# Softmax denominators of the second-half query quads: all key tiles, diagonal ones included, summed on GpSimd ahead of one ones-matmul per head

A Trainium2 kernel in raw Bass, reviewed for correctness before it was run.

## The reference

~~~python
import numpy as np
import jax
import jax.numpy as jnp
def _softmax(x, axis=-1):
    return jax.nn.softmax(x, axis=axis)
def _gelu(x):
    return jax.nn.gelu(x, approximate=True)
def _silu(x):
    return jax.nn.silu(x)
def _sigmoid(x):
    return jax.nn.sigmoid(x)
def _layernorm(x, axis=-1, eps=1e-05):
    m = jnp.mean(x, axis=axis, keepdims=True)
    v = jnp.var(x, axis=axis, keepdims=True)
    return (x - m) / jnp.sqrt(v + eps)
def _scatter_add(tgt, idx, src, axis=0):
    return tgt.at[idx].add(src)
def _segment_sum(src, seg, n):
    return jax.ops.segment_sum(src, seg, n)
kernel_name = 'mk_macaron_d1_jaxref_r8_b58ce0'
def setup_inputs(seed: int=0):
    np.random.seed(seed)
    _w = jnp.asarray
    def _L0_attn_setup():
        import jax, jax.numpy as jnp
        import numpy as np
        D_MODEL, N_HEADS, N_KV, HEAD_DIM, D_LAT = (128, 8, 2, 128, 32)
        N_REP = N_HEADS // N_KV
        B, T = (2, 256)
        key = jax.random.key(seed)
        ks = jax.random.split(key, 8)
        s = lambda fan_in: 1.0 / np.sqrt(fan_in)
        return {'x': jax.random.normal(ks[0], (B, T, D_MODEL), jnp.float32), 'wq': jax.random.normal(ks[1], (D_MODEL, N_HEADS * HEAD_DIM), jnp.float32) * s(D_MODEL), 'wk_down': jax.random.normal(ks[2], (D_MODEL, N_KV * D_LAT), jnp.float32) * s(D_MODEL), 'wv_down': jax.random.normal(ks[3], (D_MODEL, N_KV * D_LAT), jnp.float32) * s(D_MODEL), 'wk_up': jax.random.normal(ks[4], (D_LAT, HEAD_DIM), jnp.float32) * s(D_LAT), 'wv_up': jax.random.normal(ks[5], (D_LAT, HEAD_DIM), jnp.float32) * s(D_LAT), 'wo': jax.random.normal(ks[6], (N_HEADS * HEAD_DIM, D_MODEL), jnp.float32) * s(N_HEADS * HEAD_DIM)}
    _L0_attn_in = _L0_attn_setup()
    def _L0_ffn_setup():
        import jax, jax.numpy as jnp
        import numpy as np
        TOP_K = 2
        EPS = 1e-10
        key = jax.random.key(seed)
        k1, k2, k3, k4 = jax.random.split(key, 4)
        B, S, H, E = (4, 256, 128, 8)
        tokens = jax.random.normal(k1, (B, S, H), dtype=jnp.float32)
        router_w = jax.random.normal(k2, (E, H), dtype=jnp.float32) * (1.0 / np.sqrt(H))
        router_b = jax.random.normal(k3, (E,), dtype=jnp.float32) * 0.01
        expert_weights = jax.random.normal(k4, (E, H, H), dtype=jnp.float32) * (1.0 / np.sqrt(H))
        return {'tokens': tokens, 'router_w': router_w, 'router_b': router_b, 'expert_weights': expert_weights}
    _L0_ffn_in = _L0_ffn_setup()
    _d = {'L0_attn_x': _L0_attn_in['x'], 'L0_attn_wq': _L0_attn_in['wq'], 'L0_attn_wk_down': _L0_attn_in['wk_down'], 'L0_attn_wv_down': _L0_attn_in['wv_down'], 'L0_attn_wk_up': _L0_attn_in['wk_up'], 'L0_attn_wv_up': _L0_attn_in['wv_up'], 'L0_attn_wo': _L0_attn_in['wo'], 'L0_ffn_router_w': _L0_ffn_in['router_w'], 'L0_ffn_router_b': _L0_ffn_in['router_b'], 'L0_ffn_expert_weights': _L0_ffn_in['expert_weights']}
    _x0 = _d['L0_attn_x']
    _d['L0_attn_x'] = jax.random.normal(jax.random.fold_in(jax.random.key(seed), 1), (4, 1024, 128), dtype=_x0.dtype)
    del _x0
    return _d
def reference(L0_attn_x, L0_attn_wq, L0_attn_wk_down, L0_attn_wv_down, L0_attn_wk_up, L0_attn_wv_up, L0_attn_wo, L0_ffn_router_w, L0_ffn_router_b, L0_ffn_expert_weights):
    def _L0_attn_ref(x, wq, wk_down, wv_down, wk_up, wv_up, wo):
        import jax, jax.numpy as jnp
        import numpy as np
        D_MODEL, N_HEADS, N_KV, HEAD_DIM, D_LAT = (128, 8, 2, 128, 32)
        N_REP = N_HEADS // N_KV
        B, T = (2, 256)
        Bq, Tq, _ = x.shape
        scale = HEAD_DIM ** (-0.5)
        q = (x @ wq).reshape(Bq, Tq, N_KV, N_REP, HEAD_DIM)
        k_lat = (x @ wk_down).reshape(Bq, Tq, N_KV, D_LAT)
        v_lat = (x @ wv_down).reshape(Bq, Tq, N_KV, D_LAT)
        k = jnp.einsum('bkhl,ld->bkhd', k_lat, wk_up)
        v = jnp.einsum('bkhl,ld->bkhd', v_lat, wv_up)
        scores = jnp.einsum('bqhrd,bkhd->bhrqk', q, k) * scale
        causal = jnp.tril(jnp.ones((Tq, Tq), dtype=bool))
        scores = jnp.where(causal, scores, jnp.finfo(scores.dtype).min)
        probs = jax.nn.softmax(scores, axis=-1)
        y = jnp.einsum('bhrqk,bkhd->bqhrd', probs, v)
        y = y.reshape(Bq, Tq, N_HEADS * HEAD_DIM)
        return y @ wo
    def _L0_ffn_ref(tokens, router_w, router_b, expert_weights):
        import jax, jax.numpy as jnp
        import numpy as np
        TOP_K = 2
        EPS = 1e-10
        B, S, H = tokens.shape
        E = expert_weights.shape[0]
        logits = jnp.einsum('bsh,eh->bse', tokens, router_w) + router_b
        probs = jax.nn.softmax(logits, axis=-1)
        top_p, top_i = jax.lax.top_k(probs, TOP_K)
        w = top_p / (jnp.sum(top_p, axis=-1, keepdims=True) + EPS)
        x = tokens.reshape(-1, H)
        idx = top_i.reshape(-1, TOP_K)
        wf = w.reshape(-1, TOP_K)
        y_all = jnp.einsum('nh,ehd->ned', x, expert_weights)
        y_k = jnp.take_along_axis(y_all, idx[:, :, None], axis=1)
        out = jnp.einsum('nk,nkh->nh', wf, y_k)
        acc = jnp.clip(jnp.sum(wf, axis=-1), EPS, None)
        out = (out / acc[:, None]).reshape(B, S, H)
        scale = 1.0 + jnp.sum(w, axis=-1, keepdims=True) * EPS
        return out * scale
    x = L0_attn_x
    x = x + 0.5 * _L0_ffn_ref(_layernorm(x, axis=-1), L0_ffn_router_w, L0_ffn_router_b, L0_ffn_expert_weights)
    x = x + _L0_attn_ref(_layernorm(x, axis=-1), L0_attn_wq, L0_attn_wk_down, L0_attn_wv_down, L0_attn_wk_up, L0_attn_wv_up, L0_attn_wo)
    x = x + 0.5 * _L0_ffn_ref(_layernorm(x, axis=-1), L0_ffn_router_w, L0_ffn_router_b, L0_ffn_expert_weights)
    return x
_drawn_inputs = setup_inputs
def setup_inputs(seed=0):
    import zlib
    import numpy as np
    out = dict(_drawn_inputs(seed))
    spreads = {}
    factors = {}
    for name, (base, spread) in spreads.items():
        noise = np.random.default_rng([zlib.crc32(name.encode()), seed]).standard_normal(out[name].shape)
        drawn = base * np.exp(spread * noise) if base else spread * noise
        out[name] = jnp.asarray(drawn.astype(out[name].dtype))
    for name, factor in factors.items():
        out[name] = (out[name] * factor).astype(out[name].dtype)
    return out
~~~

## The kernel before

This version passed the check below.

Parts that the change does not touch are left out, as marked.

~~~python
from collections import defaultdict, namedtuple
from contextlib import ExitStack
import concourse.bass as bass
from concourse import mybir
F32 = mybir.dt.float32
F32R = mybir.dt.float32r
BF16 = mybir.dt.bfloat16
FP16 = mybir.dt.float16
ALU = mybir.AluOpType
ACT = mybir.ActivationFunctionType
AX = mybir.AxisListType
NB, T, D = 4, 1024, 128
P = 128
NT = T // P
CH = 512
NC = T // CH
TC = CH // P
NN = NB * NC
NE = 8
NH, NKV, DL = 8, 2, 32
NR = NH // NKV
SCALE = float(D) ** -0.5
LN_EPS = 1e-5
EPS = 1e-10
MASKED = -1e30
LOWEST = -3e38
MROW = 3 * DL
KROWS = MROW + 2
MUNIT = 64.0
TINY = 1e-30
QUADS = [(c, g) for c in range(NC) for g in range(NKV)]
NQ = len(QUADS)
QTILES = [TC * (c + 1) for c, g in QUADS]
def quad_slots(q):
    d = TC * QUADS[q][0]
    return [[(j, r, 0)] for j in range(d + 1) for r in range(NR)] \
        + [[(d + 1, r, 0), (d + 3, r, CH - P)] for r in range(NR)] \
        + [[(d + 2, r, 0), (d + 2, r + 1, CH // 2)] for r in range(0, NR, 2)]
SLOTS = [quad_slots(q) for q in range(NQ)]
QLEN = [len(l) for l in SLOTS]
QSTART = [sum(QLEN[:q]) for q in range(NQ)]
NS = sum(QLEN)
NG = sum(QTILES)
NALL = NB * NS
NST = 2
MX, ST, OB, DB, FB = 0, 2, 4, 5, 6
NP = 16
PV_LAG = 3
SUM_LAG = 0
HALF = NE // 2
STAT_STEPS = 7
GATE_STEPS = 26
N_DMA = 16
CONST_STEPS = 11
Pace = namedtuple("Pace", "bn stats stat_slots power xn xt xt_step logits route route_slots y "
                          "bn_1 stats_1 power_1 xn_1 xt_1 key query query_step value")
QUICK = Pace(bn=0, stats=1, stat_slots=2, power=3, xn=4, xt=7, xt_step=0, logits=9, route=10, route_slots=4, y=15,
             bn_1=6, stats_1=14, power_1=16, xn_1=17, xt_1=20, key=22, query=23, query_step=1, value=26)
SECOND = Pace(bn=0, stats=1, stat_slots=2, power=3, xn=4, xt=14, xt_step=0, logits=16, route=25, route_slots=5, y=37,
              bn_1=6, stats_1=14, power_1=16, xn_1=17, xt_1=20, key=22, query=23, query_step=1, value=26)
WIDE = Pace(bn=0, stats=3, stat_slots=2, power=6, xn=9, xt=14, xt_step=2, logits=20, route=23, route_slots=6, y=33,
            bn_1=6, stats_1=16, power_1=18, xn_1=20, xt_1=23, key=26, query=27, query_step=2, value=31)
PER_TILE = 3
Unit = namedtuple("Unit", "f index n count start pace")
FRONT = [Unit(0, 0, 0, 1, -70, QUICK), Unit(0, 1, 1, 1, -64, SECOND)] \
    + [Unit(0, b + 1, b * NC, NC, (b - 1) * NS - (14, 22, 31)[b - 1], WIDE) for b in range(1, NB)]
BACK = [Unit(1, b, b * NC, NC, (b + 1) * NS + 12, WIDE) for b in range(NB - 1)] \
    + [Unit(1, NB - 1, NN - 2, 1, NALL - NS + 54, QUICK), Unit(1, NB, NN - 1, 1, NALL + 11, QUICK)]
UNITS = sorted(FRONT + BACK, key=lambda u: u.start + u.pace.y)
UNIT = {(u.f, u.n + i): u for u in UNITS for i in range(u.count)}
TILES = [(u.f, u.n + i, t) for u in UNITS for i in range(u.count) for t in range(TC)]
TILE = {k: i for i, k in enumerate(TILES)}
LO, HI = -72, NALL + 48
def join_slot(n):
    b, c = divmod(n, NC)
    return b * NS + (33, 79)[c]
def tile_slot(f, n, t):
    u = UNIT[f, n]
    return u.start + u.pace.y + ((n - u.n) * TC + t) * PER_TILE
def stack_slot(n, g, planned):
    b, c = divmod(n, NC)
    q = c * NKV + g
    free = (b - 1) * NS + QSTART[q] + QLEN[q] + 2
    return max(planned, free) if b else planned
PLAN = defaultdict(list)
for _u in UNITS:
# ... lines 87 to 92 left out
    for _i in range(_u.count):
# ... lines 94 to 100 left out
        for _t in range(TC):
# ... lines 102 to 107 left out
            if _u.f == 0:
                PLAN["bn_1", _y + (_p.bn_1 if _t < TC - 1 else 4)].append((_n, _t))
        _y = tile_slot(_u.f, _n, 0)
        if _u.f:
# ... lines 112 to 130 left out
        PLAN["value_copy", _y + _p.value + 1].append(_n)
for _n in range(NN):
    for _t in range(TC):
        PLAN["join", join_slot(_n) + _t].append((_n, _t))
    PLAN["joined", join_slot(_n) + TC].append(_n)
def quad_of(ls):
    return max(q for q in range(NQ) if QSTART[q] <= ls)
def score(n):
    b, ls = divmod(n, NS)
    q = quad_of(ls)
    return b, q, SLOTS[q][ls - QSTART[q]]
def first_query(q, j):
    return max(0, j - TC * QUADS[q][0]) * P
def on_diagonal(q, j):
    return j >= TC * QUADS[q][0]
def weights_at(q, j):
    at = {r: (i, k) for i, held in enumerate(SLOTS[q]) for t, r, k in held if t == j}
    return [at[r] for r in range(NR)]
ORDER = [sorted(range(QTILES[q]), key=lambda j: (weights_at(q, j)[-1][0], j)) for q in range(NQ)]
GROUPS = [(b, q, j) for b in range(NB) for q in range(NQ) for j in ORDER[q]]
GROUP = {g: i for i, g in enumerate(GROUPS)}
def group_end(b, q, j):
    return b * NS + QSTART[q] + weights_at(q, j)[-1][0]
PV_AT, PV_SLOT = {}, {}
for _g in GROUPS:
    _s = group_end(*_g) + PV_LAG
    while _s in PV_AT:
        _s += 1
    PV_AT[_s], PV_SLOT[_g] = _g, _s
def quad_end(Q):
    b, q = divmod(Q, NQ)
    return PV_SLOT[b, q, ORDER[q][-1]]
def max_blocks(q):
    c, g = QUADS[q]
    blocks = []
    for i in range(c * TC, (c + 1) * TC):
        for k in range(c + 1):
            w = min(CH, (i + 1) * P - k * CH)
            n = CH // w if w <= CH // 2 else 1
            blocks += [(i, k * CH, w, list(range(r, r + n))) for r in range(0, NR, n)]
    return blocks
def summed(q):
    c, g = QUADS[q]
    return list(range(c * TC + 1)) if c else []
def sum_count(Q):
    b, q = divmod(Q, NQ)
    return 2 * (b * sum(len(summed(i)[1:]) for i in range(NQ)) + sum(len(summed(i)[1:]) for i in range(q + 1)))
def sum_done(b, q, j, pair):
    return sum_count(b * NQ + q) - 2 * len(summed(q)[1:]) + 2 * (max(j, 1) - 1) + pair + 1
SUM_AT = defaultdict(list)
for _b in range(NB):
    for _q in range(NQ):
        for _j in summed(_q)[1:]:
            for _i in range(2):
                SUM_AT[group_end(_b, _q, _j) + SUM_LAG + 2 * _i].append((_b, _q, _j, _i))
MAXIMA = [(b, q) + m for b in range(NB) for q in range(NQ) for m in max_blocks(q)]
QMAX = [len(max_blocks(q)) for q in range(NQ)]
MSTART = [sum(QMAX[:q]) for q in range(NQ)]
NM = sum(QMAX)
def max_slot(m):
    b, i = divmod(m, NM)
    first, early, third, last = ((-14, (1, 1), (10, 27), (22, 27)), (-21, (1, 1), (16, 27), (18, 27)), (-29, (1, 1), (22, 27), (20, 27)),
                                 (-36, (72, 76), (72, 76), (72, 76)))[b]
    for n, (slots, blocks) in zip((MSTART[2], QMAX[2], QMAX[3]), (early, third, last)):
        if i < n:
            return b * NS + first + i * slots // blocks
        i -= n
        first += n * slots // blocks
MAX_AT = {}
for _m in range(NB * NM):
    MAX_AT.setdefault(max_slot(_m), []).append(_m)
def quad_maxima(Q):
    b, q = divmod(Q, NQ)
    return b * NM + MSTART[q] + QMAX[q]
def row_slot(Q):
    return max_slot(quad_maxima(Q) - 1) + 2
ROW_AT, END_AT = {}, {}
for _q in range(NB * NQ):
    ROW_AT[row_slot(_q)] = _q
    END_AT[quad_end(_q)] = _q
assert all(row_slot(_q) <= _q // NQ * NS + QSTART[_q % NQ] - 1 for _q in range(NB * NQ))
assert all(max_slot(_m) <= max_slot(_m + 1) for _m in range(NB * NM - 1))
HOME = {}
NOBODY = (None, LO)
HELD = {_k: NOBODY for _k in (FB, FB + 1, MX, MX + 1, ST, ST + 1)}
PREPARED = -26
def in_ring(k, s):
    if k < ST:
        return s >= PREPARED
    return k >= FB or s < -4 or s > NALL + 2
def take_home(s, use, until):
# ... lines 222 to 225 left out
for _s in range(LO, HI):
    if _s == 0:
        SCORES_AFTER = [HELD[ST + _i][0] for _i in range(NST)]
# ... lines 229 to 255 left out
def macaron(nc, x, wq, wk_down, wv_down, wk_up, wv_up, wo, router_w, router_b, experts, out):
    ctx = ExitStack()
    with ctx:
        def sb(name, shape, dt=F32):
            return ctx.enter_context(nc.sbuf_tensor(name, shape, dt))
        def sem(name):
            return ctx.enter_context(nc.semaphore(name))
        def sems(name, n):
            return [sem(f"{name}{i}") for i in range(n)]
        bank = [ctx.enter_context(nc.psum_tensor(f"bank{i}", [P, CH], F32)) for i in range(8)]
# ... lines 266 to 290 left out
        x2 = sb("x2", [P, 2 * NC, TC, D])
        prob = sb("prob", [P, NP, CH])
        sums = sb("sums", [P, NKV, NR, CH])
        den_t = sb("den_t", [P, CH])
        r_t = sb("r_t", [P, CH])
# ... lines 296 to 373 left out
        st_done = sem("st_done")
        p_ready = sem("p_ready")
        pv_done = sem("pv_done")
        sum_step = sem("sum_step")
# ... lines 378 to 382 left out
        STACK_DMAS = 3
        def cols(c):
            return slice(c * CH, (c + 1) * CH)
        def xt_home(l, n):
            return n % 2 + (2 if l == 2 else 0)
        def norm_tiles(l, n, chunks=1):
            return slice(n * TC, (n + chunks) * TC)
        def runs(l, n):
            return n + 1 if l == 1 else UNIT[l // 2, n].index + 1
        def routed(f, n):
            return (UNIT[f, n].index + 1) * GATE_STEPS
        def gate_of(f, n, t):
            u = UNIT[f, n]
            return gate[:, f, u.index % 2, (n - u.n) * TC + t]
        def route_bank(u):
            home = home_of(("logits", u.f, u.n))
# ... lines 399 to 408 left out
        def x_out(f, n):
            b, c = divmod(n, NC)
            return x2[:, n % 4] if f else x1[:, b % 2, c * TC:(c + 1) * TC]
        def tokens(ap, n):
            b, c = divmod(n, NC)
# ... lines 414 to 416 left out
        def _(sp):
# ... lines 418 to 433 left out
            def stack_keys(n):
                b, c = divmod(n, NC)
                sp.wait_ge(klo_ready, n + 1)
                need(sp, st_done, (b - 1) * NS)
                for i, part in enumerate((k_hi, k_hi, k_lo)):
                    sp.dma_start(k_stack[i * DL:(i + 1) * DL, b % 2, :, cols(c)],
                                 part[:, n % 2, :]).then_inc(k_stacked[c], N_DMA)
            def stack_queries(n, g):
                b, c = divmod(n, NC)
                q = c * NKV + g
                sp.wait_ge(qlo_ready, n * NKV + g + 1)
                need(sp, st_done, (b - 1) * NS + QSTART[q] + QLEN[q])
                for i, part in enumerate((q_hi, q_lo, q_hi)):
                    sp.dma_start(q_stack[i * DL:(i + 1) * DL, c, g * NR:(g + 1) * NR, :],
                                 part[:, n % 2, g, :]).then_inc(stacked[q], N_DMA)
            def stack_maxima(Q):
                c, g = QUADS[Q % NQ]
                sp.wait_ge(mlo_ready, Q + 1)
                for i, part in enumerate((mT_hi, mT_lo)):
# ... lines 453 to 471 left out
        def _(pool):
            steps = [0]
            def step(ins):
                ins.then_inc(const_step, 1)
                steps[0] += 1
                pool.wait_ge(const_step, steps[0])
            def select(out, base, pattern, cm, op=ALU.not_equal, fill=1.0):
                step(nc.gpsimd.affine_select(out=out, in_=out, compare_op=op, fill=fill, base=base,
                                             pattern=pattern, channel_multiplier=cm))
            step(nc.gpsimd.memset(ident[:], 0.0))
            select(ident[:], 0, [[-1, P]], 1)
            step(nc.gpsimd.memset(half_power[:], -0.5))
            step(nc.gpsimd.memset(ident_b[:], 0.0))
            select(ident_b[:], 0, [[-1, P]], 1)
            step(nc.gpsimd.memset(mask_qk[:], 0.0))
            select(mask_qk[:, CH - P:CH], 0, [[-1, P]], 1, ALU.is_ge, MASKED)
            step(nc.gpsimd.memset(mask_kq[:], 0.0))
            select(mask_kq[:], 0, [[1, P]], -1, ALU.is_ge, MASKED)
            step(nc.gpsimd.memset(mask_qk_b[:], 0.0))
            select(mask_qk_b[:], 0, [[-1, P]], 1, ALU.is_ge, MASKED)
            assert steps[0] == CONST_STEPS
            def norm_power(l, n, chunks):
                at, run = norm_tiles(l, n, chunks), runs(l, n)
                pool.wait_ge(stat_step[l], run * STAT_STEPS)
                nc.gpsimd.tensor_tensor(rstd[:, l, at], var_eps[:, l, at], half_power[:, 0:chunks * TC], ALU.pow)\
                    .then_inc(rstd_step[l], 1)
                pool.wait_ge(rstd_step[l], run * 2 - 1)
                nc.gpsimd.tensor_tensor(shift[:, l, at], neg_mean[:, l, at], rstd[:, l, at], ALU.mult)\
                    .then_inc(rstd_step[l], 1)
            def finish_tile(f, n, t):
                tile = TILE[f, n, t]
                if t == 0 and f == 0:
                    need(pool, x2_ready, n - 3)
                pair = pair_sum[:, tile % 2]
                pool.wait_ge(act_picked, (tile + 1) * HALF)
                pool.wait_ge(dve_picked, (tile + 1) * HALF)
                nc.gpsimd.tensor_tensor(pair, dve_sum[:, tile % 2, 1:3], scaled[:, tile % 2, 2:4], ALU.add)\
                    .then_inc(pair_step, 1)
                pool.wait_ge(pair_step, 2 * tile + 1)
                nc.gpsimd.tensor_tensor(pair[:, 0], pair[:, 0], pair[:, 1], ALU.add).then_inc(pair_step, 1)
                pool.wait_ge(pair_step, 2 * tile + 2)
                nc.gpsimd.tensor_tensor(x_out(f, n)[:, t, :], pair[:, 0], dve_sum[:, tile % 2, 0], ALU.add)\
                    .then_inc(tile_done, 1)
            def normalise(Q):
                b, q = divmod(Q, NQ)
                c, g = QUADS[q]
                pool.wait_ge(o_copied, Q + 1)
                pool.wait_ge(den_step, 3 * Q + 3)
                need(pool, attn_done, b * NC + c - 1)
                nc.gpsimd.tensor_tensor(yT[:, g, cols(c)], o_sb[:], r_t[:], ALU.mult).then_inc(y_ready, 1)
            def add_weights(b, q, j, pair):
                Q, g = b * NQ + q, QUADS[q][1]
                heads = slice(2 * pair, 2 * pair + 2)
                new, first = (prob[:, at % NP:at % NP + 2, :] for at in
                              (b * NS + QSTART[q] + weights_at(q, i)[2 * pair][0] for i in (j, 0)))
                into = sums[:, g, heads, :]
                if j == 1 and pair == 0:
                    need(pool, pv_done, (GROUP[b - 1, q, ORDER[q][-1]] + 1) if b else 0)
                if j > 1:
                    pool.wait_ge(sum_step, sum_done(b, q, j, pair) - 2)
                pool.wait_ge(p_ready, b * NS + QSTART[q] + weights_at(q, j)[2 * pair + 1][0] + 1)
                nc.gpsimd.tensor_tensor(into, first if j == 1 else into, new, ALU.add).then_inc(sum_step, 1)
            for s in range(LO, HI):
                if s - 2 in END_AT:
                    normalise(END_AT[s - 2])
                for u in PLAN["power", s]:
                    norm_power(2 * u.f, u.n, u.count)
                for n in PLAN["power_1", s]:
                    norm_power(1, n, 1)
                for f, n, t in PLAN["finish", s]:
                    finish_tile(f, n, t)
                for add in SUM_AT[s]:
                    add_weights(*add)
        @block.scalar
        def _(act):
            def copy(dst, src, scale=1.0):
                return nc.scalar.activation(dst, src, ACT.Copy, scale=scale)
            def prepare_small():
                act.wait_ge(prep_pe, 1)
                copy(upT[:], bank[0][:, 0:2 * DL]).then_inc(prep_act, 1)
                copy(rwT[:], bank[0][:, 2 * DL:2 * DL + NE]).then_inc(prep_act, 1)
                copy(down_k[:].rearrange("p (l g) -> p l g", g=NKV),
                     down[:, 0:NKV * DL].rearrange("p (g l) -> p l g", g=NKV)).then_inc(prep_act, 1)
            def prepare_queries():
                for n in range(2):
                    act.wait_ge(prep_pe, 2 + n)
                    copy(wqT[:, n * TC:(n + 1) * TC, :].rearrange("p h d -> p (h d)"), bank[(MX + 1, DB)[n]][:])\
                        .then_inc(prep_act, 1)
            def prepare_rest():
                act.wait_ge(prep_pe, 4)
                for g in range(NKV):
                    copy(aq[:, g * P:(g + 1) * P].rearrange("p (l r) -> p l r", r=NR),
                         bank[OB][:, g * P:(g + 1) * P].rearrange("p (r l) -> p l r", r=NR)).then_inc(prep_act, 1)
                act.wait_ge(prep_pe, 5)
                copy(wo_lat[:].rearrange("p g n -> p (g n)"), bank[MX + 1][:, 0:NKV * D]).then_inc(prep_act, 1)
            prepare_small()
            def standardise(l, n, half):
                if half == 0:
                    act.wait_ge(rstd_step[l], runs(l, n) * 2)
                    if l == 1:
                        act.wait_ge(xT_psum[0], n + 1)
                    else:
                        need(act, xT_psum[1 if l == 0 else 2], n - 1)
                for t in range(2 * half, 2 * half + 2):
                    at = n * TC + t
                    nc.scalar.activation(xn[:, xt_home(l, n), t, :], x_in(l, n)[:, t, :], ACT.Identity,
                                         bias=shift[:, l, at:at + 1],
                                         scale=rstd[:, l, at:at + 1]).then_inc(xn_ready[l], 1)
            def keep_transposed(l, n):
                if l == 0:
# ... lines 582 to 588 left out
            def gate_exponent(u):
                act.wait_ge(gate_step[u.f], u.index * GATE_STEPS + 3)
                nc.scalar.activation(g_e[:, 0:u.count * TC], g_s[:, 0:u.count * TC], ACT.Exp).then_inc(gate_exp[u.f], 1)
            def scale_tile(f, n, t):
# ... lines 593 to 620 left out
            def exponent(n):
                act.wait_ge(st_done, n + 1)
                if n >= NP:
                    b, q, held = score(n - NP)
                    act.wait_ge(pv_done, max(GROUP[b, q, j] for j, r, at in held) + 1)
                    for j, r, at in held:
                        if j in summed(q):
                            act.wait_ge(sum_step, sum_done(b, q, j, r // 2))
                nc.scalar.activation(prob[:, n % NP, :], bank[ST + n % NST][:], ACT.Exp,
                                     scale=exp_scale[:, 0:1]).then_inc(p_ready, 1)
            def maxima_high(Q):
                act.wait_ge(mT_psum, Q + 1)
                need(act, m_row[(Q - 2) % NQ], ((Q - 2) // NQ + 1) * 2 * N_DMA)
                copy(mT_hi[:, Q % 2, :], home_of(("row", Q))[0:NR * TC, 0:P], 1.0 / MUNIT).then_inc(mhi_ready, 1)
            def output(Q):
                b, q = divmod(Q, NQ)
                act.wait_ge(pv_done, GROUP[b, q, ORDER[q][-1]] + 1)
                need(act, y_ready, Q)
                copy(o_sb[:], bank[OB][:]).then_inc(o_copied, 1)
# ... lines 640 to 664 left out
        def _(dve):
            V = nc.vector
# ... lines 667 to 673 left out
            def prepare_rest():
                dve.wait_ge(prep_act, 7)
                V.tensor_reduce(out=peak[:, 0:1], in_=bank[OB][:, 0:NH * DL], op=ALU.max, axis=AX.X,
                                apply_absolute_value=True).then_inc(peak_step, 1)
                dve.wait_ge(small_loaded, 5 * N_DMA)
                V.tensor_reduce(out=peak[:, 1:2], in_=down[:, 0:NKV * DL], op=ALU.max, axis=AX.X,
                                apply_absolute_value=True).then_inc(peak_step, 1)
            def prepare_units():
                dve.wait_ge(peak_pe, 1)
                V.reduce_max(peaks[:, 0:1], bank[MX][0:2, 0:P], AX.X).then_inc(peak_step, 1)
                dve.wait_ge(peak_step, 3)
                V.tensor_scalar(peaks[:, 2:4], ident[0:2, 0:2], peaks[:, 0:1], TINY, ALU.mult, ALU.max)\
                    .then_inc(peak_step, 1)
                dve.wait_ge(peak_pe, 2)
# ... lines 688 to 694 left out
            def statistics(l, n, chunks, lo, hi):
                at, run = norm_tiles(l, n, chunks), runs(l, n)
                def step(i, op, *args, **kw):
                    if lo <= i < hi:
                        if i == 0:
                            dve.wait_ge(bn_done[l], (n + chunks) * TC)
                        else:
                            dve.wait_ge(stat_step[l], (run - 1) * STAT_STEPS + i)
                        op(*args, **kw).then_inc(stat_step[l], 1)
                mean_e, mean_o = (stats[:, l, at, i] for i in (1, 4))
                means, squares = (stats[:, l, at, i:i + 4:3] for i in (1, 2))
                nm, df, ve = neg_mean[:, l, at], diff[:, l, at], var_eps[:, l, at]
                step(0, V.reduce_sum, nm, means, AX.X)
                step(1, V.tensor_tensor, df, mean_e, mean_o, ALU.subtract)
# ... lines 709 to 713 left out
            def routing(u, lo, hi):
# ... lines 715 to 722 left out
                def step(i, after, op, *args, **kw):
                    if lo <= i < hi:
# ... lines 725 to 729 left out
                        else:
                            dve.wait_ge(gate_step[f], u.index * GATE_STEPS + after + 1)
                        if i == 9:
                            dve.wait_ge(gate_exp[f], u.index + 1)
                        op(*args, **kw).then_inc(gate_step[f], 1)
                step(0, None, V.tensor_tensor, p_l, logits, bias_b, ALU.add)
# ... lines 736 to 793 left out
            def reduce(m):
# ... lines 795 to 801 left out
                if len(heads) > 1:
                    V.reduce_max(into, seen[:].rearrange("p (h k) -> p h k", k=w), AX.X).then_inc(mx_red, 1)
                elif k + w == (i + 1) * P:
                    need(dve, mx_red, m - 1)
                    V.tensor_tensor_reduce(out=masked[:, m % 2, 0:w], in0=seen[:, 0:w], in1=mask_qk[:, CH - w:CH],
                                           op0=ALU.add, op1=ALU.max, scale=1.0, scalar=LOWEST,
                                           accum_out=into).then_inc(mx_red, 1)
                else:
                    V.reduce_max(into, seen[:, 0:w], AX.X).then_inc(mx_red, 1)
            def merge(Q):
                dve.wait_ge(mx_red, quad_maxima(Q))
# ... lines 813 to 818 left out
            def denominators(Q, step):
                if step == 0:
                    b, q = divmod(Q, NQ)
                    dve.wait_ge(pv_done, GROUP[b, q, ORDER[q][-1]] + 1)
                    V.transpose(den_t[:], bank[DB][:]).then_inc(den_step, 1)
                elif step == 1:
# ... lines 825 to 836 left out
            for s in range(LO, HI):
# ... lines 838 to 854 left out
                for l, n in PLAN["bn", s]:
                    if l == 0:
                        dve.wait_ge(x_loaded[n % 4], (n // 4 + 1) * N_DMA)
                    else:
                        dve.wait_ge(x2_ready, n + 1)
                    halves(l, n, range(TC))
# ... lines 861 to 877 left out
                for u, i in PLAN["route", s]:
                    if u.n == 0 and u.f == 0 and i == 2:
                        prepare_rest()
                chains(s, 2)
        @block.tensor
        def _(pe):
# ... lines 884 to 891 left out
            def prepare_rest():
# ... lines 893 to 899 left out
                for h in range(NH):
                    last = mm(bank[OB][:, h * DL:(h + 1) * DL], wqT[:, h, :], upT[:, 0:DL],
                              start=True, stop=True)
                last.then_inc(prep_pe, 1)
                pe.wait_ge(wo_loaded, N_DMA)
                for h in range(NH):
                    g, r = divmod(h, NR)
                    last = mm(bank[MX + 1][r * DL:(r + 1) * DL, g * D:(g + 1) * D], upT[:, DL:2 * DL], wo_sb[:, h, :],
                              start=True, stop=True)
                last.then_inc(prep_pe, 1)
            def prepare_units():
                pe.wait_ge(peak_step, 2)
                nc.tensor.transpose(bank[MX][0:2, 0:P], peak[:], ident[:]).then_inc(peak_pe, 1)
                pe.wait_ge(peak_step, 4)
                mm(bank[MX][:, 0:2], ones_row[:], peaks[:, 2:4], start=True, stop=True).then_inc(peak_pe, 1)
            prepare_small()
            def release(use):
# ... lines 917 to 923 left out
                elif what == "scores":
                    pe.wait_ge(p_ready, of[0])
                elif what == "join":
                    pe.wait_ge(x2_ready, of[0] + 1)
# ... lines 928 to 931 left out
                elif what == "y":
                    f, m, j = of
                    pe.wait_ge(dve_picked if j % 2 else act_picked, (TILE[f, m, j // 2] + 1) * HALF)
                elif what == "k":
                    pe.wait_ge(klo_ready, of[0] + 1)
                elif what == "q":
                    pe.wait_ge(qlo_ready, of[0] * NKV + of[1] + 1)
                else:
                    pe.wait_ge(v_ready, of[0] + 1)
            def take(use):
# ... lines 942 to 945 left out
            def transposes(l, n):
                into = take(("xt", l, n))
                pe.wait_ge(xn_ready[l], (n + 1) * TC)
                for i in range(TC):
                    last = nc.tensor.transpose(into[:, i * P:(i + 1) * P], xn[:, xt_home(l, n), i, :], ident[:])
                last.then_inc(xT_psum[l], 1)
            def router(f, n):
                u = UNIT[f, n]
                logits = take(("logits", f, n)) if n == u.n else home_of(("logits", f, u.n))
                if f == 0 and n == 0:
                    pe.wait_ge(prep_act, 2)
                pe.wait_ge(xT_ready[2 * f], n + 1)
                for t in range(TC):
                    k = (n - u.n) * TC + t
                    last = mm(logits[:, k * NE:(k + 1) * NE], x_part(2 * f, n, t * P, (t + 1) * P), rwT[:],
                              start=True, stop=True)
                last.then_inc(logits_done[f], 1)
            def expert_products(f, n, j):
# ... lines 964 to 966 left out
                mm(take(("y", f, n, j))[:], x_part(2 * f, n, t * P, (t + 1) * P), we[:, cols(half)],
                   start=True, stop=True).then_inc(y_done, 1)
            nk = NKV * DL
            def key_projection(n):
                if n == 0:
                    pe.wait_ge(prep_act, 8)
                into = take(("k", n))
                pe.wait_ge(xT_ready[1], n + 1)
                mm(into[0:nk, :], down_k[:], x_part(1, n), start=True, stop=True).then_inc(k_done, 1)
            def query_projection(n, g):
                mm(take(("q", n, g))[:], aq[:, g * P:(g + 1) * P], x_part(1, n), start=True, stop=True).then_inc(q_done, 1)
            def value_projection(n):
                into = take(("v", n))
                for t in range(TC):
                    last = mm(into[:, t * nk:(t + 1) * nk], x_part(1, n, t * P, (t + 1) * P), down[:, nk:],
                              start=True, stop=True)
                last.then_inc(v_done, 1)
            def maxima_row(Q):
                into = take(("row", Q))
                if QUADS[Q % NQ][0]:
                    pe.wait_ge(m_merged, (Q // NQ) * NKV + Q % NKV + 1)
                else:
                    pe.wait_ge(mx_red, quad_maxima(Q))
                nc.tensor.transpose(into[0:NR * TC, 0:P], m_fin[:, Q % 2].rearrange("p r i -> p (r i)"), ident[:])\
                    .then_inc(mT_psum, 1)
            def maximum(m):
                b, q, i, k, w, heads = MAXIMA[m]
                c, g = QUADS[q]
                into = take(("block", m))
                if m == quad_maxima(b * NQ + q) - QMAX[q]:
                    for k_c in range(c + 1):
                        pe.wait_ge(k_stacked[k_c], (b + 1) * STACK_DMAS * N_DMA)
                    pe.wait_ge(stacked[q], (b + 1) * STACK_DMAS * N_DMA)
                beside = len(heads) > 1
                for n, r in enumerate(heads):
                    last = mm(into[:, n * w:(n + 1) * w],
                              q_stack[0:MROW, c, g * NR + r, (i % TC) * P:(i % TC + 1) * P],
                              k_stack[0:MROW, b % 2, g, k:k + w], start=n == 0, stop=not beside, skip_group_check=beside)
                if beside:
                    every = w // P
                    last = mm(into[:].rearrange("p (h k) -> p h k", k=P)[:, every - 1::every, :], ident_b[:],
                              mask_qk_b[:].unsqueeze(1).to_broadcast([P, CH // w, P]), start=False, stop=True,
                              skip_group_check=True)
                last.then_inc(mx_done, 1)
            def scores(n):
                b, q, held = score(n)
                c, g = QUADS[q]
                if n % NS == QSTART[q]:
                    pe.wait_ge(m_row[q], (b + 1) * 2 * N_DMA)
                if n < NST:
                    release(SCORES_AFTER[n])
                else:
                    pe.wait_ge(p_ready, n - NST + 1)
                into = bank[ST + n % NST]
                diagonal = on_diagonal(q, held[0][0])
                for j, r, at in held:
                    off = first_query(q, j)
                    last = mm(into[:, at:at + CH - off], k_stack[:, b % 2, g, j * P:(j + 1) * P],
                              q_stack[:, c, g * NR + r, off:CH], start=at == 0, stop=not diagonal,
                              skip_group_check=diagonal)
                if diagonal:
                    squares = into[:].rearrange("p (n q) -> p n q", q=P)[:, 0:held[-1][2] // P + 1:max(1, held[-1][2] // P), :]
                    last = mm(squares, ident_b[:], mask_kq[:].unsqueeze(1).to_broadcast([P, len(held), P]),
                              start=False, stop=True, skip_group_check=True)
                last.then_inc(st_done, 1)
            def weighted_values(b, q, j):
                c, g = QUADS[q]
                off = first_query(q, j)
                first, final = j == ORDER[q][0], j == ORDER[q][-1]
                weights = [prob[:, (b * NS + QSTART[q] + i) % NP, at:at + CH - off] for i, at in weights_at(q, j)]
                if first:
                    need(pe, o_copied, b * NQ + q)
                    need(pe, den_step, (b * NQ + q - 1) * 3 + 1)
                    pe.wait_ge(v_ready, b * NC + c + 1)
                pe.wait_ge(p_ready, group_end(b, q, j) + 1)
                for r in range(NR):
                    last = mm(bank[OB][r * DL:(r + 1) * DL, off:CH], v_lat[:, b % 2, j, g, :], weights[r],
                       start=first, stop=final, skip_group_check=True)
                if j not in summed(q):
                    for r in range(NR):
                        last = mm(bank[DB][r * DL:(r + 1) * DL, off:CH], ones[:], weights[r],
                                  start=j == next(i for i in ORDER[q] if i not in summed(q)),
                                  stop=final and not summed(q), skip_group_check=True)
                if final and summed(q):
                    pe.wait_ge(sum_step, sum_count(b * NQ + q))
                    for r in range(NR):
                        last = mm(bank[DB][r * DL:(r + 1) * DL, :], ones[:], sums[:, g, r, :],
                                  start=False, stop=True, skip_group_check=True)
                last.then_inc(pv_done, 1)
            def join(n, i):
                b, c = divmod(n, NC)
                into = home_of(("join", n)) if i else take(("join", n))
                if i == 0:
                    pe.wait_ge(y_ready, b * NQ + (c + 1) * NKV)
                t = c * TC + i
                for g in range(NKV):
                    last = mm(into[:, i * D:(i + 1) * D], yT[:, g, t * P:(t + 1) * P], wo_lat[:, g, :],
                              start=g == 0, stop=g == NKV - 1)
                if i == TC - 1:
                    last.then_inc(attn_done, 1)
            for s in range(LO, HI):
                if s in ROW_AT:
                    maxima_row(ROW_AT[s])
                if 0 <= s < NALL:
                    scores(s)
                for m in MAX_AT.get(s, []):
                    maximum(m)
                if s in PV_AT:
                    weighted_values(*PV_AT[s])
                for n, t in PLAN["join", s]:
                    join(n, t)
                for l, n in PLAN["xt_1", s]:
                    transposes(l, n)
                for n in PLAN["key", s]:
                    key_projection(n)
                for n, g in PLAN["query", s]:
                    query_projection(n, g)
                for n in PLAN["value", s]:
                    value_projection(n)
                for l, n in PLAN["xt", s]:
                    transposes(l, n)
                for f, n in PLAN["logits", s]:
                    router(f, n)
                    if (f, n) == (0, 0):
                        prepare_rest()
                for f, n, j in PLAN["y", s]:
                    if (f, n, j) == (0, 0, 4):
                        prepare_units()
                    expert_products(f, n, j)
_INS = ["L0_attn_x", "L0_attn_wq", "L0_attn_wk_down", "L0_attn_wv_down", "L0_attn_wk_up", "L0_attn_wv_up",
        "L0_attn_wo", "L0_ffn_router_w", "L0_ffn_router_b", "L0_ffn_expert_weights"]
def kernel(**inputs):
    import numpy as np
    import concourse.bacc as bacc
    from concourse.bass_utils import run_bass_kernel_spmd
    nc = bacc.Bacc("TRN2", target_bir_lowering=False, num_devices=1)
    arrays, args = {}, []
    for name in _INS:
        a = np.ascontiguousarray(inputs[name])
        arrays[f"in_{name}"] = a
        args.append(nc.dram_tensor(f"in_{name}", a.shape, mybir.dt.from_np(a.dtype), kind="ExternalInput").ap())
    out = nc.dram_tensor("out_x", (NB, T, D), F32, kind="ExternalOutput").ap()
# ... lines 1109 to 1112 left out
~~~

## The change

For the quads with `c == 1`, the denominator was built from GpSimd sums of the five full-width key tiles plus ones-matmuls on the PE for the three narrower diagonal tiles. The change has GpSimd add the diagonal tiles into `sums` as well, each over only its live columns. The PE then needs only one group of four ones-matmuls per quad, at its last key tile. `summed`, `sum_done`, `add_weights` and the start/stop flags on `bank[DB]` are reworked to follow the `ORDER` of the tiles.

~~~diff
--- before.py
+++ after.py
@@ -169,15 +169,14 @@
             n = CH // w if w <= CH // 2 else 1
             blocks += [(i, k * CH, w, list(range(r, r + n))) for r in range(0, NR, n)]
     return blocks
 def summed(q):
-    c, g = QUADS[q]
-    return list(range(c * TC + 1)) if c else []
+    return ORDER[q] if QUADS[q][0] else []
 def sum_count(Q):
     b, q = divmod(Q, NQ)
     return 2 * (b * sum(len(summed(i)[1:]) for i in range(NQ)) + sum(len(summed(i)[1:]) for i in range(q + 1)))
 def sum_done(b, q, j, pair):
-    return sum_count(b * NQ + q) - 2 * len(summed(q)[1:]) + 2 * (max(j, 1) - 1) + pair + 1
+    return sum_count(b * NQ + q) - 2 * len(summed(q)[1:]) + 2 * (max(summed(q).index(j), 1) - 1) + pair + 1
 SUM_AT = defaultdict(list)
 for _b in range(NB):
     for _q in range(NQ):
         for _j in summed(_q)[1:]:
@@ -519,18 +518,21 @@
                 pool.wait_ge(den_step, 3 * Q + 3)
                 need(pool, attn_done, b * NC + c - 1)
                 nc.gpsimd.tensor_tensor(yT[:, g, cols(c)], o_sb[:], r_t[:], ALU.mult).then_inc(y_ready, 1)
             def add_weights(b, q, j, pair):
-                Q, g = b * NQ + q, QUADS[q][1]
-                heads = slice(2 * pair, 2 * pair + 2)
-                new, first = (prob[:, at % NP:at % NP + 2, :] for at in
-                              (b * NS + QSTART[q] + weights_at(q, i)[2 * pair][0] for i in (j, 0)))
-                into = sums[:, g, heads, :]
+                g, off = QUADS[q][1], first_query(q, j)
+                slots = [(b * NS + QSTART[q] + i, at) for i, at in weights_at(q, j)[2 * pair:2 * pair + 2]]
+                (one, at), (two, beside) = slots
+                new = prob[:, one % NP:one % NP + 2, at:at + CH - off] if two > one else \
+                    prob[:, one % NP, :].rearrange("p (h q) -> p h q", h=2)
+                first = (b * NS + QSTART[q] + 2 * pair) % NP
+                first = prob[:, first:first + 2, :]
+                into = sums[:, g, 2 * pair:2 * pair + 2, off:CH]
                 if j == 1 and pair == 0:
                     need(pool, pv_done, (GROUP[b - 1, q, ORDER[q][-1]] + 1) if b else 0)
                 if j > 1:
                     pool.wait_ge(sum_step, sum_done(b, q, j, pair) - 2)
-                pool.wait_ge(p_ready, b * NS + QSTART[q] + weights_at(q, j)[2 * pair + 1][0] + 1)
+                pool.wait_ge(p_ready, two + 1)
                 nc.gpsimd.tensor_tensor(into, first if j == 1 else into, new, ALU.add).then_inc(sum_step, 1)
             for s in range(LO, HI):
                 if s - 2 in END_AT:
                     normalise(END_AT[s - 2])
@@ -1044,15 +1046,14 @@
                        start=first, stop=final, skip_group_check=True)
                 if j not in summed(q):
                     for r in range(NR):
                         last = mm(bank[DB][r * DL:(r + 1) * DL, off:CH], ones[:], weights[r],
-                                  start=j == next(i for i in ORDER[q] if i not in summed(q)),
-                                  stop=final and not summed(q), skip_group_check=True)
+                                  start=first, stop=final, skip_group_check=True)
                 if final and summed(q):
                     pe.wait_ge(sum_step, sum_count(b * NQ + q))
                     for r in range(NR):
                         last = mm(bank[DB][r * DL:(r + 1) * DL, :], ones[:], sums[:, g, r, :],
-                                  start=False, stop=True, skip_group_check=True)
+                                  start=True, stop=True, skip_group_check=True)
                 last.then_inc(pv_done, 1)
             def join(n, i):
                 b, c = divmod(n, NC)
                 into = home_of(("join", n)) if i else take(("join", n))
~~~

## The check

The check is the build for the chip, then a run in the instruction-level simulator with its race detector on. The run must end, and the outputs must be finite and agree with the reference within bounds. The ways it can end:

A. it passes
B. a data race: two accesses to the same memory (SBUF, PSUM or DRAM) that nothing orders, a PSUM bank conflict among them
C. a semaphore race: a wait that different increments can meet, or an increment or clear that is not ordered with a wait and can change what the wait sees
D. deadlock or hang: instructions wait on each other for ever, whether the build finds the cycle, the simulator stops, or the run times out
E. NaN or inf turns up in an output or on the way
F. wrong values: finite, but they differ from the reference by more than the check allows
G. a read of memory that was never written or still holds another tile's data, or an access out of bounds
H. the build refuses the kernel: no space, an operand or instruction that the hardware rules do not allow, or a check of the builder such as low-precision accumulation
I. the chip stops the program with an error

## The review, before the run

**Numbers.** Quads 2 and 3 have 26 slots each. Tiles 0–4 use slots 4j to 4j+3. Tiles 5 and 7 share slots 20–23, at columns 0 and 384. Tile 6 uses slots 24 and 25, two heads per slot. So `ORDER` is [0,1,2,3,4,5,7,6], and each quad makes 7 × 2 = 14 increments of `sum_step`.

**Order of the adds against `sum_done` (least trusted).** `sum_done` numbers the adds as if they ran (j,0),(j,1),(next j,0),(next j,1). The real order comes from `SUM_AT[group_end(_b, _q, _j) + SUM_LAG + 2 * _i]`. Tiles 5 and 7 both have `group_end` 23.
- Slot 23 holds (5,0) and (7,0).
- Slot 25 holds (5,1), (7,1) and (6,0).
- Slot 27 holds (6,1).

With base the count before the quad, these complete as base+9 through base+14 in that order. The guard is `pool.wait_ge(sum_step, sum_done(b, q, j, pair) - 2)`:
- (5,0) waits for base+7, which is (4,0). Safe.
- (7,0) waits for 11−2 = base+9, which is (5,0). Safe.
- (5,1) waits for base+8, which is (4,1). Safe.
- (7,1) waits for 12−2 = base+10, which is (7,0). The add it depends on, (5,1), is base+11. **Not covered.**
- (6,0) waits for base+11; its last same-pair writer, (7,0), is base+10. Safe.
- (6,1) waits for base+12, which is (7,1). Safe.

(5,1) writes `sums[:, g, 2:4, 128:512]`. (7,1) reads and writes `sums[:, g, 2:4, 384:512]` immediately afterwards, so 128 columns of two heads overlap. The other wait on (7,1), `p_ready` at slot 23 + 1, is one that (5,1) has already passed, and it says nothing about (5,1) completing. No other semaphore intervenes. This recurs for both quads in all four batches.

Both instructions run on GpSimd, but this kernel does not treat program order as completion. `pair_step` is waited for between adds on the same partitions, every `const_step` is waited for, and DVE waits on `mx_red` merely to rewrite the scratch `masked`. The race detector most likely demands such a wait here too. Values in the simulator would probably still be right if execution is in order.

**Reuse of `prob` by `exponent`.** Slots 22 and 23 hold tiles 5 and 7 and wait for both `sum_done` values. The larger, base+12, is truly (7,1), so the low number for (5,1) does no harm. Slots 20 and 21 wait for base+11, which is past (7,0). Slots 24 and 25 wait for 13 and 14. Safe.

**`sums` across batches.** The first add waits for the previous batch's last `pv_done` of the same quad, which follows the PE's read. The PE's read waits for `sum_count`, which counts all 14 adds. Safe.

**Shapes.** Where a pair lies in two slots, the first is always even modulo 16, so `one % NP + 2` never runs past 16. Widths are 512, 384, 256 and 128, matching `off:CH`. Tile 6 splits one 512-column slot as [2, 256] against `sums[..., 256:512]`. `first` is used only at j = 1, at full width. Safe.

**`bank[DB]`.** For `c == 1`, four matmuls with `start=True` write four separate 32-partition quadrants over all 512 columns. The PSUM page of the Trainium skill says `first_mm` clears per bank and quadrant, so they do not disturb each other. The `den_step` wait at the first tile still precedes them. For `c == 0` the flags are equivalent to the old ones. Safe.

**Progress.** The last add sits at slot 27 and the PE waits for it at slot 28. Besides `sum_step` at base+12, which GpSimd's own earlier adds reach, it waits only for `p_ready` of slot 25. No cycle appears in the visible code.

**Numerics.** Every live column receives each key tile once, in fp32. The dead columns of the diagonal tiles are skipped. Safe.

Chances: A 8%, B 86%, C 2%, D 2%, E 0.5%, F 0.5%, G 0.5%, H 0.4%, I 0.1%.

Forecast: B.

## The result

The version failed with a data race.

~~~text
RaceCondition: Single-core race (core 0)
READ(sums) without proper synchronization with prior op WRITE(sums) which is Pool instruction #89, but this READ is only synchronized with Pool instructions through #88.
Prior Instruction I-459 :  PL TensorTensor wait:S[p_ready]>=44 out=[dt.float32@sums_set+1152:[[4096, 128], [512, 2], [1, 384]]] in=[dt.float32@sums_set+1152:[[4096, 128], [512, 2], [1, 384]], dt.float32@prob_set+5120:[[8192, 128], [512, 2], [1, 384]]] op=AluOpType.add  update:S[sum_step]++1
Current Instruction I-462 :  PL TensorTensor wait:S[p_ready]>=44 out=[dt.float32@sums_set+1408:[[4096, 128], [512, 2], [1, 128]]] in=[dt.float32@sums_set+1408:[[4096, 128], [512, 2], [1, 128]], dt.float32@prob_set+5504:[[8192, 128], [512, 2], [1, 128]]] op=AluOpType.add  update:S[sum_step]++1
~~~

## The repair

A later version passed the same check. Against the failing version:

~~~diff
--- before.py
+++ after.py
@@ -173,21 +173,23 @@
     return ORDER[q] if QUADS[q][0] else []
 def sum_count(Q):
     b, q = divmod(Q, NQ)
     return 2 * (b * sum(len(summed(i)[1:]) for i in range(NQ)) + sum(len(summed(i)[1:]) for i in range(q + 1)))
 def sum_done(b, q, j, pair):
     return sum_count(b * NQ + q) - 2 * len(summed(q)[1:]) + 2 * (max(summed(q).index(j), 1) - 1) + pair + 1
 SUM_AT = defaultdict(list)
 for _b in range(NB):
     for _q in range(NQ):
+        _s = 0
         for _j in summed(_q)[1:]:
             for _i in range(2):
-                SUM_AT[group_end(_b, _q, _j) + SUM_LAG + 2 * _i].append((_b, _q, _j, _i))
+                _s = max(_s + 1, group_end(_b, _q, _j) + SUM_LAG + _i)
+                SUM_AT[_s].append((_b, _q, _j, _i))
 MAXIMA = [(b, q) + m for b in range(NB) for q in range(NQ) for m in max_blocks(q)]
 QMAX = [len(max_blocks(q)) for q in range(NQ)]
 MSTART = [sum(QMAX[:q]) for q in range(NQ)]
 NM = sum(QMAX)
 def max_slot(m):
     b, i = divmod(m, NM)
     first, early, third, last = ((-14, (1, 1), (10, 27), (22, 27)), (-21, (1, 1), (16, 27), (18, 27)), (-29, (1, 1), (22, 27), (20, 27)),
                                  (-36, (72, 76), (72, 76), (72, 76)))[b]
     for n, (slots, blocks) in zip((MSTART[2], QMAX[2], QMAX[3]), (early, third, last)):
~~~

## Why

**The fault.** The change makes `summed(q)` return `ORDER[q]` for the quads with `c == 1`, but it leaves the line that places the adds as it was:

`SUM_AT[group_end(_b, _q, _j) + SUM_LAG + 2 * _i].append((_b, _q, _j, _i))`

`sum_done` numbers the adds in the order (j,0), (j,1), then the next tile. That numbering is true only if GpSimd runs them in that order.

Before the change it did. Tiles 1 to 4 end four slots apart, so the second pair of one tile, two slots later, still came before the next tile's first pair. Tiles 5 and 7 share slots, so their `group_end` is the same, and tile 6 ends only two slots later.

**Counting out quad 2 of batch 0.** Here `QSTART` is 20 and the count before the quad is 0. Tiles 1 to 4 give the first eight increments of `sum_step`.
- Tiles 5 and 7 both have `group_end` 43. Slot 43 holds (5,0) and (7,0), which are increments 9 and 10.
- Tile 6 has `group_end` 45. Slot 45 holds (5,1), (7,1) and (6,0), which are increments 11, 12 and 13.
- Slot 47 holds (6,1), increment 14.

`sum_done` gives (5,1) the number 10 and (7,0) the number 11, the reverse of what happens. For (7,1) the guard `pool.wait_ge(sum_step, sum_done(b, q, j, pair) - 2)` waits for 12 − 2 = 10. That increment is made by (7,0), on the other pair of heads. The add whose result (7,1) reads is (5,1), increment 11, and no wait of (7,1) covers it; the first wait in the queue for 11 is that of (6,0), which comes after (7,1).

**The message matches.** `sums_set+1152` is 2 × 512 + 128: group 0, heads 2 and 3, from column 128, width 384. That is (5,1). `sums_set+1408` is 2 × 512 + 384 with width 128, which is (7,1). Both have `wait:S[p_ready]>=44`, which is slot 43 + 1. `prob_set+5120` is slot 42 modulo 16 = 10, and 5504 adds the 384 columns where tile 7 lies. The read is synchronised one Pool instruction short of the write. That agrees with a wait met by the add just before (5,1), if no other Pool instruction stood between them; the lines shown do not settle that.

**The repair.** The slot is now a running `_s`, set to 0 for each quad, used as the key in `SUM_AT[_s].append` and computed by

`_s = max(_s + 1, group_end(_b, _q, _j) + SUM_LAG + _i)`

Slots within a quad now strictly increase in the order in which the loop lists the adds. In this quad they become (5,0) 43, (5,1) 44, (7,0) 45, (7,1) 46, (6,0) 47 and (6,1) 48. Increments 9 to 14 then fall in the order that `sum_done` assumes. The unchanged wait of (7,1) for 10 now means (5,1), and (7,0), (6,0) and (6,1) each wait for their own pair's previous add. This restores the dependency and does not merely quiet the checker.

The step from `2 * _i` to `_i` is not needed for the ordering, since the `max` alone keeps the slots apart; it changes only the pacing. Nothing else in the repair diff changes.

**Not settled.** The checker reported one pair of instructions. By the arithmetic the fault recurs in quad 3 and in the other batches, but no run above shows that. Whether the failing version would have produced right values is not run.

## On a chip

Nothing shown settles it. The GPSIMD page of the Trainium skill reports stale reads on trn2 when a Pool instruction reads partitions that a different core wrote in the preceding one, whereas here each core reads back only the partitions of `sums` that it wrote itself, a case the page neither clears nor condemns. If a stale read did occur, part of tile 5's contribution to the last 128 queries' denominators would be lost for heads 2 and 3; this is reasoned from the code.

## The review in hindsight

The forecast was right and named the pair of instructions that the checker reported. The deciding step was listing the adds by slot rather than by their formula number, and then comparing the two: "(7,1) waits for 12−2 = base+10, which is (7,0). The add it depends on, (5,1), is base+11." The column ranges it gave, `128:512` and `384:512` on heads 2 and 3, are the ones in the message.

It also argued against the tempting exit that one engine's program order might be enough, by pointing to how the kernel itself waits on `pair_step` and `const_step`. Its other clearances, for `prob`, `bank[DB]` and the reuse of `sums`, are consistent with the later pass, since the repair touched only the placement of the adds. Its remark that the simulator's values would probably be right was not run.

## What to carry to other kernels

When a semaphore wait is a number computed from a position in a list, write out the order in which the increments are really issued and compare it with that list. When a schedule gains items, look for ones with equal or nearly equal slots: an offset such as `2 * _i` that kept widely spaced items in order can interleave close ones. A count that is reached shows that so many increments happened, not that the intended producer made one of them. This race detector refused a read after a write on one GpSimd queue because no wait covered the writer, so check for such a wait.
